# A change to a kernel

A Trainium2 kernel in raw Bass. Each change is traced through the code before it is run; then its result is given, and at the end why.

## The inputs

From the reference program:

~~~python
kernel_name = 'mk_conv_attn_hybrid_d2_conv_nhwc256_r4_432037'
~~~

The reference program's inputs, by name, type and shape:

~~~text
x: float32 [4, 16, 16, 64]
L0_conv_offset_w: float32 [3, 3, 64, 27]
L0_conv_offset_b: float32 [1, 1, 1, 27]
L0_conv_dcn_weight: float32 [64, 64, 3, 3]
L1_attn_w_qkv: float32 [768, 64]
L1_attn_w_out: float32 [64, 256]
L1_attn_b_out: float32 [64]
L1_attn_w1: float32 [256, 64]
L1_attn_wv: float32 [256, 64]
L1_attn_w2: float32 [64, 256]
L1_attn_ln1_g: float32 [64]
L1_attn_ln1_b: float32 [64]
L1_attn_ln2_g: float32 [64]
L1_attn_ln2_b: float32 [64]
L1_ffn_U_i: float32 [64, 64]
L1_ffn_V_i: float32 [64, 64]
L1_ffn_b_i: float32 [64]
L1_ffn_U_f: float32 [64, 64]
L1_ffn_V_f: float32 [64, 64]
L1_ffn_b_f: float32 [64]
L1_ffn_U_c: float32 [64, 64]
L1_ffn_V_c: float32 [64, 64]
L1_ffn_b_c: float32 [64]
L1_ffn_U_o: float32 [64, 64]
L1_ffn_V_o: float32 [64, 64]
L1_ffn_b_o: float32 [64]
~~~

## The kernel

This version passes the check below. Parts that the changes do not touch are left out, as marked.

~~~python
from contextlib import ExitStack
import numpy as np
import concourse.bass as bass
from concourse import mybir
F32 = mybir.dt.float32
BF16 = mybir.dt.bfloat16
ALU = mybir.AluOpType
ACT = mybir.ActivationFunctionType
AX = mybir.AxisListType
P = 128
B, SIDE, C = 4, 16, 64
N = SIDE * SIDE
TAPS = 9
OFFS = 3 * TAPS
OFFS2 = 2 * OFFS
ZC = TAPS * C // 2
HALVES = N // P
NHEADS, HD = 8, 32
HG = NHEADS * HD // P
HPG = NHEADS // HG
DFF = 256
FT = DFF // P
TT = 32
NT = N // TT
STEPS = TT
HC = C // 2
RING = 2 * STEPS
HATS_AT = 3
DISTANCES_AT = 1
SOONER = 3
OM_TILE = 32
BATCH = 3
TOKENS_AT = (4, 7, 10)
CHANNELS_AT = (5, 8, 11)
KEYS_AT = (6, 9)
VALUES_AT = (6, 9)
SLOTS = 2 * BATCH
TURNS = 3
SOON = 2
UNIT_RING = 4
FIRST = -9
EXP_SHIFT = 20.0
HEADS = (11, 19)
FIRST_TILE_FROM = 18
RESIDUALS = 16
PROJECT = 18
SUMMED = 21
WIDEN = 20
GELU = 20
PROJECTED = 19
GATED = 22
PRODUCT = 23
NARROW = 24
NARROWED = 26
STATS = (21, 26, 28)
AGGR = (22, 26, 29)
CENTRED = (24, 27)
SCALED = (25, 28, 30)
CELL_INPUT = 30
CELL_READY = 31
LEAD = 32
OUT_LAG = 2
GN_EPS = LN_EPS = 1e-5
COLS_LOAD = 5632
COLS_GROUPS = 2560
NS_STEP = 780
NS_FILL = 54
MOST = 3 * 512
COLS_EARLY = 512
NS_SCORES, NS_TURN, NS_WEIGH, NS_QUERIES = 570, 300, 320, 580
NS_PROJECT, NS_WIDEN, NS_NARROW, NS_INPUT, NS_PRELOAD, NS_STATES = 430, 545, 420, 140, 600, 210
K_ID, K_PAIR = 0, P
K_BASE = K_PAIR + P
K_GRID = K_BASE + HALVES * TAPS * 2
K_SUM = K_GRID + SIDE
K_END = K_SUM + OFFS2
CW_OW, CW_OB = 0, TAPS * OM_TILE
CW_END = CW_OB + 1
AW_QKV, AW_OUT, AW_W1, AW_WV = 0, 768, 768 + HG * C, 768 + HG * C + DFF
AW_W2 = AW_WV + DFF
AW_BO = AW_W2 + FT * C
AW_END = AW_BO + 1
LW_V, LW_U, LW_END = 0, 3 * C, 6 * C
VEC_BO, VEC_G1, VEC_B1, VEC_G2, VEC_B2 = range(5)
def hybrid_kernel(nc, x_fm2, x_fm, conv_w, dcn_w, attn_w, lstm_w, vecs, consts, out):
    ctx = ExitStack()
    with ctx:
        def sb(name, shape, dt=F32):
            return ctx.enter_context(nc.sbuf_tensor(name, shape, dt))
        def bank(name):
            return ctx.enter_context(nc.psum_tensor(name, [P, 512], F32))
        def sem(name):
            return ctx.enter_context(nc.semaphore(name))
        X2 = sb("X2", [P, 2, N])
        X = sb("X", [C, B, N])
        CW = sb("CW", [P, CW_END])
        DW = sb("DW", [P, TAPS * C])
        AW = sb("AW", [P, AW_END])
        LW = sb("LW", [C + 1, LW_END])
        VEC = sb("VEC", [P, 5, C])
        K = sb("K", [P, K_END])
# ... lines 102 to 105 left out
        OW = CW[:, CW_OW:CW_OB].rearrange("p (t o) -> p t o", t=TAPS)
        OB = CW[:, CW_OB:CW_OB + 1]
# ... lines 108 to 114 left out
        XN = sb("XN", [P, 2, SIDE + 2, SIDE + 2])
        XC = sb("XC", [P, 2, N])
        OM = sb("OM", [P, 2, N])
        POS = sb("POS", [P, 2, HALVES, 2, 2 * TAPS])
        MK = sb("MK", [P, 2, HALVES, 2, TAPS])
        HAT = sb("HAT", [P, B, HALVES, TAPS, 2, SIDE])
        A = sb("A", [P, SLOTS, HALVES, N])
        AT = sb("AT", [P, SLOTS, 2, HALVES, P])
        Z = sb("Z", [P, 2, B, TAPS, C])
        T0F = sb("T0F", [C, B, N])
        T0 = sb("T0", [P, NT, C])
        st0 = sb("st0", [P, B, HALVES, 9])
        mv0 = sb("mv0", [P, B, HALVES, 2])
        rs0 = sb("rs0", [P, B, HALVES])
        T0T = sb("T0T", [P, B, HALVES, C])
        YT = sb("YT", [P, B, HALVES, 2, C])
        Y = sb("Y", [P, NT, C])
        YB = sb("YB", [P, NT, C])
        TB = sb("TB", [P, NT, C])
        YF = sb("YF", [P, B, N])
        KF = sb("KF", [P, HG, B, N])
        V = sb("V", [P, B, HALVES, NHEADS * HD])
        QS = sb("QS", [P, HG, B, TT])
        nmax = sb("nmax", [P, UNIT_RING])
        rinv = sb("rinv", [P, UNIT_RING])
        E = sb("E", [P, UNIT_RING, N])
        ET = sb("ET", [P, UNIT_RING, HALVES, P])
        O = sb("O", [P, HG, TT, B])
        AY = sb("AY", [P, P])
        R1 = sb("R1", [P, C])
        R2 = sb("R2", [P, C])
        X1 = sb("X1", [P, C])
        GE = sb("GE", [P, FT, P])
        FF = sb("FF", [P, FT, P])
        st = sb("st", [P, 3, 9])
        mv = sb("mv", [P, 3, 2])
        rs = sb("rs", [P, 3, 1])
        half_neg = sb("half_neg", [P, NT])
        T1 = sb("T1", [P, NT, C])
        LN3 = sb("LN3", [P, C])
        XT = sb("XT", [C + 1, NT, TT, B])
        VW = sb("VW", [P, 3, C])
        UW = sb("UW", [C + 1, 3, C])
        H = sb("H", [P, RING, B])
        SU = sb("SU", [C, B, 3])
        TO = sb("TO", [C, B])
        OUT = sb("OUT", [P, 2, C])
        FB = sb("FB", [P, 512], BF16)
        banks = [bank(f"bank{i}") for i in range(8)]
        b_misc, b_om, b_omt = banks[0], (banks[1], banks[7]), (banks[2], banks[6])
        b_z = [(banks[i], banks[j]) for i, j in ((3, 4), (5, 6), (0, 1), (3, 4), (5, 3), (6, 7), (5, 3), (6, 7))]
        b_at = [banks[2], banks[0], banks[1]]
        b_cv = banks[4:6]
        b_x, b_y, b_k = banks[3], banks[6], banks[7]
        b_c0, b_c1, b_cs, b_s0, b_s1, b_et, b_pv, b_t = banks
        b_cell = [b_c0, b_c1]
        b_s = [b_s0, b_s1]
        b_s_first = [b_s1, b_c1, b_et, b_s1, b_c1, b_s0, b_pv, b_t]
        b_et_first, b_pv_first, b_pv_last = b_cs, b_c0, b_et
        b_et_last = {5: b_s1, 6: b_c1, 7: b_s0}
        CS = b_cs[C:P, 0:3 * B].rearrange("p (b q) -> p b q", q=3)
        TC = b_cs[C:P, 3 * B:4 * B]
        GT = b_cs[0:C, 0:3 * B].rearrange("p (b q) -> p b q", q=3)
        ld_x, ld_x1, ld_cw, ld_dw, ld_aw, ld_lw, ld_k, ld_v, zeroed, fb_zero, cs_zero = (sem(n) for n in (
            "ld_x", "ld_x1", "ld_cw", "ld_dw", "ld_aw", "ld_lw", "ld_k", "ld_v", "zeroed", "fb_zero", "cs_zero"))
        eps_set = sem("eps_set")
        v_link = sem("v_link")
        gn_sent, gn_avg, gn_var, gn_rs, xn_done, xc_done = (sem(n) for n in (
            "gn_sent", "gn_avg", "gn_var", "gn_rs", "xn_done", "xc_done"))
        om_mm, om_sb, omt_done, mask_act, pos_done, dist, hat_abs, hat_act = (sem(n) for n in (
            "om_mm", "om_sb", "omt_done", "mask_act", "pos_done", "dist", "hat_abs", "hat_act"))
        z_mm, z_sb, a_done, at_mm, at_sb, cv_mm, t0f_done = (sem(n) for n in (
            "z_mm", "z_sb", "a_done", "at_mm", "at_sb", "cv_mm", "t0f_done"))
        t0_mm, t0_sb, ln0_st, ln0_mv, ln0_rs, y_done, yt_mm, yf_done = (sem(n) for n in (
            "t0_mm", "t0_sb", "ln0_st", "ln0_mv", "ln0_rs", "y_done", "yt_mm", "yf_done"))
        t0_moved, y_moved, e_first = sem("t0_moved"), sem("y_moved"), sem("e_first")
        k_mm, k_sb, v_mm, v_sb, yb_done = (sem(n) for n in ("k_mm", "k_sb", "v_mm", "v_sb", "yb_done"))
        q_mm, q_done, s_mm, s_max, e_done, e_inv, e_norm, et_mm, et_sb, pv_mm, o_done = (sem(n) for n in (
            "q_mm", "q_done", "s_mm", "s_max", "e_done", "e_inv", "e_norm", "et_mm", "et_sb", "pv_mm", "o_done"))
        yf_mm, o_early = sem("yf_mm"), sem("o_early")
        y_mm, r_done, ay_done, h_mm, ge_done, ff_done, ff_mm, t_mv, t_rs, t1_done, ln3_done, xt_mm, xt_done = (
            sem(n) for n in ("y_mm", "r_done", "ay_done", "h_mm", "ge_done", "ff_done", "ff_mm", "t_mv",
                             "t_rs", "t1_done", "ln3_done", "xt_mm", "xt_done"))
        centred, x1_done = sem("centred"), sem("x1_done")
        s_neg, gated = sem("s_neg"), sem("gated")
        st_done = sem("st_done")
        lw_done, ig_mm, o_mm, gates, o_gate, u_done, cell, tanh_c, h_done = (sem(n) for n in (
            "lw_done", "ig_mm", "o_mm", "gates", "o_gate", "u_done", "cell", "tanh_c", "h_done"))
        out_mm, out_add, stored = (sem(n) for n in ("out_mm", "out_add", "stored"))
        block = ctx.enter_context(nc.Block())
        GROUPS = [(b, k) for b in range(B) for k in range(TAPS)]
        UNITS = [(hg, b) for hg in range(HG) for b in range(B)]
        NU = len(UNITS)
        LAST = NT * STEPS
        def start(m):
            return m * STEPS - LEAD
        def at(g):
            return [(m, g - start(m)) for m in range(NT) if (FIRST if m else FIRST_TILE_FROM) <= g - start(m) < LEAD]
        def leaving(g):
            m, o = divmod(g - OUT_LAG, STEPS)
            return m - 1 if o == 0 and 1 <= m <= NT else None
        SCORES_AT = [-3] + [2 * u - 1 for u in range(1, NU)]
        EXP_AT = [2 * u for u in range(NU)]
        SUM_AT = [2 * u + 1 for u in range(NU)]
        TURN_AT = [2 * u + 2 for u in range(NU)]
        TURNED_AT = [2 * u + 3 for u in range(NU)]
        WEIGH_AT = [2 * u + 4 for u in range(NU)]
        def queries_at(m):
            return -6 if m == 1 else -9
        EVERY = range(start(0) + FIRST_TILE_FROM, LAST + OUT_LAG + 2)
        def unit(m, u):
            return UNITS[u] if m else (u % HG, u // HG)
        def score_bank(m, u):
            return b_s[u % 2] if m else b_s_first[u]
        def turned_bank(m, u):
            return (b_et if m else b_et_last.get(u, b_et_first))[:, 0:N]
        def sum_of(m, u):
            return score_bank(m, u)[:, N:N + 1]
        def normalised_on_pool(n):
            return n if n <= NU - 2 else max(NU, n) - 2
        def queries_ready(m):
            return B + m
        def gate_out(m, gate, rows, cols):
            half, place = ((0, 0), (0, P), (C, 0))[gate]
            return b_cell[m % 2][half + rows.start:half + rows.stop, place + cols.start:place + cols.stop]
# ... lines 240 to 260 left out
        def _(pool):
# ... lines 262 to 277 left out
            def first_root(b):
                pool.wait_ge(ln0_mv, b + 1)
                nc.gpsimd.tensor_tensor(rs0[:, b, :], mv0[:, b, :, 1], half_neg[:, 0:HALVES], ALU.pow).then_inc(ln0_rs, 1)
            def residuals(m):
                if m == 0:
                    pool.wait_ge(ld_v, 16)
                    pool.wait_ge(y_moved, 16 * B * P // TT)
                nc.gpsimd.tensor_tensor(YB[:, m, :], Y[:, m, :], VEC[:, VEC_BO, :], ALU.add).then_inc(yb_done, 1)
                if m == 0:
                    pool.wait_ge(t0_moved, 16 * B * P // TT)
                nc.gpsimd.tensor_tensor(TB[:, m, :], T0[:, m, :], VEC[:, VEC_B2, :], ALU.add).then_inc(yb_done, 1)
            def inverse_root(m, j):
                i = 3 * m + j + 1
                pool.wait_ge(t_mv, i)
                nc.gpsimd.tensor_tensor(rs[:, j, :], mv[:, j, 1:2], half_neg[:, 0:1], ALU.pow).then_inc(t_rs, 1)
            def normalised(m, u):
                i = NU * m + u
                pool.wait_ge(e_inv, i + 1)
                r = i % UNIT_RING
                nc.gpsimd.tensor_scalar(E[:, r, :], E[:, r, :], rinv[:, r:r + 1], 1.0, ALU.mult, ALU.mult
                                        ).then_inc(e_norm, 1)
# ... lines 299 to 303 left out
            for g in EVERY:
                for m, o in at(g):
                    if m > 0 and o == RESIDUALS:
                        residuals(m)
                    if m > 0 and o in SUM_AT:
                        normalised(m, SUM_AT.index(o))
                    if o in AGGR:
                        inverse_root(m, AGGR.index(o))
        @block.tensor
        def _(pe):
            def fill(cols, idle):
                while cols >= 128:
                    n = min(cols, 512)
                    nc.tensor.matmul(idle[:, 0:n], FB[:, 0:P], FB[:, 0:n], start=True, stop=True)
                    cols -= n
            pe.wait_ge(fb_zero, 1)
            fill(COLS_LOAD, banks[7])
            pe.wait_ge(ld_k, 16)
            pe.wait_ge(gn_sent, 2)
            nc.tensor.matmul(b_misc[:, 0:4], pair, gme[:].rearrange("p j s -> p (j s)"),
                             start=True, stop=True).then_inc(gn_avg, 1)
            fill(COLS_GROUPS, banks[7])
            pe.wait_ge(ld_cw, 16)
            def offsets(j):
                pe.wait_ge(xn_done, j + 1)
                for t in range(TAPS):
                    dy, dx = t // 3, t % 3
                    for h in range(2):
                        r = slice(C * h, C * (h + 1))
                        q = OM_TILE * (2 * h + t % 2)
                        mm = nc.tensor.matmul(b_om[j][q:q + OM_TILE, 0:N].rearrange("p (y x) -> p y x", y=SIDE),
                                              OW[r, t, :], XN[r, j, dy:dy + SIDE, dx:dx + SIDE],
                                              start=(t < 2), stop=(t >= TAPS - 2))
                mm.then_inc(om_mm, 1)
            def offsets_turned(j):
                pe.wait_ge(om_sb, j + 1)
                if j == 1:
                    pe.wait_ge(z_sb, 4)
                for h in range(HALVES):
                    mm = nc.tensor.matmul(b_omt[j][:, OFFS2 * h:OFFS2 * (h + 1)], OM[:, j, P * h:P * (h + 1)], partials,
                                          start=True, stop=True)
                mm.then_inc(omt_done, 1)
            def z(i):
                j, pt, m = i // 4, i // 2 % 2, i % 2
                if i == 3:
                    pe.wait_ge(z_sb, 2)
                elif i == 5:
                    pe.wait_ge(pos_done, 2)
                    pe.wait_ge(mask_act, 2)
                elif i >= 6:
                    pe.wait_ge(z_sb, 2 * (i - 1))
                for h in range(2):
                    r = slice(C * h, C * (h + 1))
                    nc.tensor.matmul(b_z[i][h][:, 0:ZC], XC[r, j, P * pt:P * (pt + 1)], DW[r, ZC * m:ZC * (m + 1)],
                                     start=True, stop=True).then_inc(z_mm, 1)
            offsets(0)
            pe.wait_ge(ld_dw, 16)
            pe.wait_ge(xc_done, 2)
            z(0)
            offsets_turned(0)
            for i in range(1, 4):
                z(i)
            offsets(1)
            def turn(g):
                pe.wait_ge(a_done, g + 1)
                if g == 0:
                    pe.wait_ge(pos_done, 1)
                    pe.wait_ge(mask_act, 1)
                elif g < TURNS:
                    pe.wait_ge(z_sb, 6)
                else:
                    pe.wait_ge(at_sb, g - TURNS + 1)
                for pt in range(2):
                    for h in range(HALVES):
                        q = 2 * pt + h
                        mm = nc.tensor.transpose(b_at[g % TURNS][:, P * q:P * (q + 1)],
                                                 A[:, g % SLOTS, h, P * pt:P * (pt + 1)], ident)
                mm.then_inc(at_mm, 1)
            def gather(g):
                b, k = GROUPS[g]
                pe.wait_ge(at_sb, g + 1)
                if k == 0:
                    pe.wait_ge(z_sb, (8, 14, 16, 16)[b])
                if k == 0 and b >= 2:
                    pe.wait_ge(t0f_done, 2 * (b - 1))
                for pt in range(2):
                    mm = nc.tensor.matmul(b_cv[b % 2][C * pt:C * (pt + 1), 0:N], Z[:, pt, b, k, :],
                                          AT[:, g % SLOTS, pt, :, :], start=(k == 0), stop=(k == TAPS - 1))
                mm.then_inc(cv_mm, 1)
            def tokens(b):
                pe.wait_ge(t0f_done, 2 * (b + 1))
                if b == 0:
                    pe.wait_ge(z_sb, 14)
                else:
                    pe.wait_ge(yf_done, b)
                for h in range(HALVES):
                    mm = nc.tensor.transpose(b_x[:, C * h:C * (h + 1)], T0F[:, b, P * h:P * (h + 1)], ident[0:C, 0:C])
                mm.then_inc(t0_mm, 1)
            def channels(b):
                pe.wait_ge(y_done, b + 1)
                for h in range(HALVES):
                    mm = nc.tensor.transpose(b_x[:, P * h:P * (h + 1)], YT[:, b, h, :, :].rearrange("p d c -> p (d c)"),
                                             ident)
                mm.then_inc(yt_mm, 1)
            def keys_queries(b):
                pe.wait_ge(ld_aw, 16)
                pe.wait_ge(yf_done, b + 1)
                if b == 0:
                    pe.wait_ge(z_sb, 4 * B)
                else:
                    pe.wait_ge(v_sb, 2 * b)
                for hg in range(HG):
                    r = slice(C * hg, C * (hg + 1))
                    nc.tensor.matmul((b_y, b_k)[hg][:, 0:N], AW[r, AW_QKV + 256 + P * hg:AW_QKV + 256 + P * (hg + 1)],
                                     YF[r, b, :], start=True, stop=True).then_inc(k_mm, 1)
                for hg in range(HG):
                    if b == B - 1:
                        mm = nc.tensor.matmul(b_x[:, TT * hg:TT * (hg + 1)], AW[0:C, AW_QKV + P * hg:AW_QKV + P * (hg + 1)],
                                              YF[0:C, b, 0:TT], start=True, stop=True)
                    else:
                        r = slice(C * hg, C * (hg + 1))
                        mm = nc.tensor.matmul((b_y, b_k)[hg][:, N:N + TT], AW[r, AW_QKV + P * hg:AW_QKV + P * (hg + 1)],
                                              YF[r, b, 0:TT], start=True, stop=True)
                mm.then_inc(q_mm, 1)
            def values(b):
                pe.wait_ge(k_sb, 2 * (b + 1))
                pe.wait_ge(q_done, b + 1)
                for h in range(HALVES):
                    r = slice(C * h, C * (h + 1))
                    mm = nc.tensor.matmul((b_y, b_k)[h][:, 0:256], YF[r, b, P * h:P * (h + 1)],
                                          AW[r, AW_QKV + 512:AW_QKV + 768], start=True, stop=True)
                mm.then_inc(v_mm, 1)
            def queries(m):
                pe.wait_ge(et_sb, NU * m)
                pe.wait_ge(r_done, 2 * m - 1)
                for hg in range(HG):
                    mm = nc.tensor.matmul(b_et[:, P * hg:P * (hg + 1)], AW[0:C, AW_QKV + P * hg:AW_QKV + P * (hg + 1)],
                                          YF[0:C, :, TT * m:TT * (m + 1)], start=True, stop=True)
                mm.then_inc(q_mm, 1)
            def scores(m, u):
                hg, b = unit(m, u)
                i = NU * m + u
                if m == 0:
                    pe.wait_ge(k_sb, 2 * (b + 1))
                    pe.wait_ge(q_done, b + 1)
                elif u == 0:
                    pe.wait_ge(q_done, queries_ready(m))
                if i == 0:
                    pe.wait_ge(t0f_done, 2 * (B - 1))
                elif i == 1:
                    pe.wait_ge(at_sb, len(GROUPS))
                elif i == 2:
                    pe.wait_ge(t0f_done, 2 * B)
                elif m == 0 and i <= 4:
                    pe.wait_ge(e_inv, i - 2)
                elif m == 0:
                    pe.wait_ge((q_done, v_sb, v_sb)[i - 5], (B, 2 * B, 2 * B)[i - 5])
                else:
                    pe.wait_ge(e_inv, i - 1)
                for h in range(HPG):
                    r = slice(HD * h, HD * (h + 1))
                    mm = nc.tensor.matmul(score_bank(m, u)[r, 0:N], QS[r, hg, b, :], KF[r, hg, b, :], start=True, stop=True)
                mm.then_inc(s_mm, 1)
            def turn_probs(m, u):
                i = NU * m + u
                if m >= 1 and u == 0:
                    pe.wait_ge(q_done, queries_ready(m))
                elif m == 0 and i >= 5:
                    pe.wait_ge(e_inv, i - 1)
                elif i >= 1:
                    pe.wait_ge(et_sb, i)
                if m == 0 and u >= NU - 2:
                    pe.wait_ge(e_first, u - (NU - 2) + 1)
                else:
                    pe.wait_ge(e_norm, normalised_on_pool(i + 1))
                for h in range(HALVES):
                    mm = nc.tensor.transpose(turned_bank(m, u)[:, P * h:P * (h + 1)],
                                             E[:, i % UNIT_RING, P * h:P * (h + 1)], ident)
                mm.then_inc(et_mm, 1)
            def weigh(m, u):
                hg, b = unit(m, u)
                i = NU * m + u
                pe.wait_ge(et_sb, i + 1)
                if m == 0:
                    pe.wait_ge(v_sb, 2 * (b + 1))
                if u == 0 and m >= 1:
                    pe.wait_ge(ff_done, m)
                if u == B and m >= 1:
                    pe.wait_ge(o_done, HG * m + 1)
                dst = b_pv if m else b_pv_last if b >= B // 2 else b_pv_first
                if m == 0 and u == NU // 2:
                    pe.wait_ge(e_inv, 3)
                for half in range(HALVES):
                    for h in range(HPG):
                        r = slice(HD * h, HD * (h + 1))
                        c = slice(P * hg + HD * h, P * hg + HD * (h + 1))
                        mm = nc.tensor.matmul(dst[r, P * hg + TT * b:P * hg + TT * (b + 1)],
                                              V[:, b, half, c], ET[:, i % UNIT_RING, half, TT * h:TT * (h + 1)],
                                              start=(half == 0), stop=(half == HALVES - 1), skip_group_check=True)
                mm.then_inc(pv_mm, 1)
            for j in range(len(GROUPS) // BATCH):
                for g in range(BATCH * j, BATCH * (j + 1)):
                    turn(g)
                if j in TOKENS_AT:
                    tokens(TOKENS_AT.index(j))
                if j in KEYS_AT:
                    keys_queries(KEYS_AT.index(j))
                if j == 1:
                    offsets_turned(1)
                if j >= 1:
                    for g in range(BATCH * (j - 1), BATCH * j):
                        gather(g)
                if 1 <= j <= 4:
                    z(3 + j)
                if j in CHANNELS_AT[:-1]:
                    channels(CHANNELS_AT.index(j))
                if j in VALUES_AT:
                    values(VALUES_AT.index(j))
            channels(2)
            for g in range(len(GROUPS) - BATCH, len(GROUPS)):
                gather(g)
            keys_queries(2)
            tokens(3)
            scores(0, 0)
            scores(0, 1)
            values(2)
            scores(0, 2)
            fill(COLS_EARLY, b_pv_first)
            channels(3)
            fill(COLS_EARLY, b_pv_first)
            keys_queries(3)
            turn_probs(0, 0)
            scores(0, 3)
            turn_probs(0, 1)
            weigh(0, 0)
            values(3)
            scores(0, 4)
            turn_probs(0, 2)
            weigh(0, 1)
            scores(0, 5)
            turn_probs(0, 3)
            weigh(0, 2)
            scores(0, 6)
            scores(0, 7)
            turn_probs(0, 4)
            weigh(0, 3)
            pe.wait_ge(e_inv, 5)
            fill(COLS_EARLY, b_et_last[6])
            turn_probs(0, 5)
            turn_probs(0, 6)
            weigh(0, 4)
            turn_probs(0, 7)
            weigh(0, 5)
            weigh(0, 6)
            weigh(0, 7)
            def project_turned(m, hg):
                pe.wait_ge(o_done, HG * m + hg + 1)
                if m == 0:
                    pe.wait_ge(o_early, 1)
                if hg == 0 and m >= 1:
                    pe.wait_ge(xt_done, m)
                if hg == 0 and m >= 2:
                    pe.wait_ge(out_add, m - 1)
                mm = nc.tensor.matmul(b_t[0:C, 0:P], AW[:, AW_OUT + C * hg:AW_OUT + C * (hg + 1)],
                                      O[:, hg, :, :].rearrange("p t b -> p (t b)"), start=(hg == 0), stop=(hg == HG - 1),
                                      skip_group_check=True)
                if hg == HG - 1:
                    mm.then_inc(yf_mm, 1)
            def project(m, hg):
                pe.wait_ge(o_done, HG * m + hg + 1)
                mm = nc.tensor.matmul(b_et[:, 0:C], O[:, hg, :, :].rearrange("p t b -> p (t b)"),
                                      AW[:, AW_OUT + C * hg:AW_OUT + C * (hg + 1)], start=(hg == 0), stop=(hg == HG - 1),
                                      skip_group_check=True)
                if hg == HG - 1:
                    mm.then_inc(y_mm, 1)
            def widen(m, part):
                dst = (b_t, b_pv)[part]
                pe.wait_ge(ay_done, m + 1)
                for j in range(FT):
                    w = AW_W1 + P * (FT * part + j)
                    mm = nc.tensor.matmul(dst[:, P * j:P * (j + 1)], AW[:, w:w + P], AY[:], start=True, stop=True)
                mm.then_inc(h_mm, 1)
            def narrow(m):
                pe.wait_ge(ff_done, m + 1)
                for j in range(FT):
                    mm = nc.tensor.matmul(b_t[:, 0:C], FF[:, j, :], AW[:, AW_W2 + C * j:AW_W2 + C * (j + 1)],
                                          start=(j == 0), stop=(j == FT - 1))
                mm.then_inc(ff_mm, 1)
            def turn_input(m):
                pe.wait_ge(ln3_done, m + 1)
                nc.tensor.transpose(b_t[0:C, 0:P], LN3[:], ident).then_inc(xt_mm, 1)
            def turn_states(m):
                pe.wait_ge(h_done, STEPS * (m + 1))
                pe.wait_ge(xt_done, min(m + 2, NT))
                r = slice(STEPS * (m % 2), STEPS * (m % 2) + STEPS)
                nc.tensor.transpose(b_t[:, 0:C], H[0:C, r, :].rearrange("p s b -> p (s b)"), ident[0:C, 0:C]
                                    ).then_inc(out_mm, 1)
            def preloaded(m, gate, steps, start):
                return nc.tensor.matmul(gate_out(m, gate, slice(0, C), slice(B * steps.start, B * steps.stop)),
                                        UW[:, gate, :], XT[:, m, steps, :].rearrange("p s b -> p (s b)"), start=start,
                                        stop=True, skip_group_check=True)
# ... lines 605 to 616 left out
            def preload_rest():
                pe.wait_ge(gates, 1)
                for gate in range(3):
                    if gate == 2:
                        pe.wait_ge(o_gate, 1)
                    preloaded(0, gate, slice(SOON, STEPS), False)
            def planned(g):
                ns = 0
                for m, o in at(g):
                    ns += NS_QUERIES * (o == queries_at(m)) + NS_SCORES * (o in SCORES_AT) + NS_WEIGH * (o in WEIGH_AT)
                    ns += NS_TURN * (o in TURN_AT) + NS_PROJECT * (o in (PROJECT, PROJECT + 1)) + NS_PROJECT // 2 * (o == PROJECT + 2)
                    ns += NS_WIDEN * (o in (WIDEN, WIDEN + 1)) + NS_NARROW * (o == NARROW)
                    ns += NS_INPUT * (o == CELL_INPUT) + NS_PRELOAD * (o == CELL_READY)
                return ns + NS_STATES * (leaving(g) is not None)
            def beside(g):
                for m, o in at(g):
# ... lines 633 to 638 left out
                    if m > 0 and o in SCORES_AT:
                        scores(m, SCORES_AT.index(o))
                    if m > 0 and o in WEIGH_AT:
                        weigh(m, WEIGH_AT.index(o))
                    if m > 0 and o in TURN_AT:
                        turn_probs(m, TURN_AT.index(o))
                    if o == PROJECT:
                        project_turned(m, 0)
# ... lines 647 to 659 left out
            def gate_sums(m, s, gate):
                for r in (slice(0, HC), slice(HC, C)):
                    mm = nc.tensor.matmul(gate_out(m, gate, r, slice(B * s, B * (s + 1))), VW[0:C, gate, r],
                                          H[0:C, (STEPS * m + s - 1) % RING, :], start=False, stop=True,
                                          skip_group_check=True)
                return mm
            for g in EVERY:
                if 0 <= g < LAST:
# ... lines 668 to 680 left out
                    fill(cols, idle)
                elif start(0) + PROJECT + 2 < g < start(0) + CELL_INPUT:
                    fill(COLS_EARLY if g < start(0) + NARROWED or g >= start(0) + CELL_INPUT - 2 else MOST, b_cell[1])
                beside(g)
        @block.scalar
        def _(act):
# ... lines 687 to 695 left out
            def z_out(i, h):
                j, pt, m = i // 4, i // 2 % 2, i % 2
                act.wait_ge(z_mm, 2 * i + h + 1)
                nc.scalar.copy(Z[:, pt, 2 * j + h, :, :].rearrange("p k f -> p (k f)")[:, ZC * m:ZC * (m + 1)],
                               b_z[i][h][:, 0:ZC]).then_inc(z_sb, 1)
            def masks(j):
                act.wait_ge(pos_done, j + 1)
                nc.scalar.activation(MK[:, j, :, :, :],
                                     b_omt[j][:, 0:HALVES * OFFS2].rearrange("p (h b o) -> p h b o", h=HALVES, b=2)
                                     [:, :, :, 2 * TAPS:OFFS], ACT.Tanh, scale=0.5).then_inc(mask_act, 1)
            def hats_abs(b, taps, n):
                v = HAT[:, b, :, taps, :, :].rearrange("p h k d v -> p h (k d v)")
                act.wait_ge(dist, n)
                nc.scalar.activation(v, v, ACT.Abs).then_inc(hat_abs, 1)
            def hats_relu(b, taps, n):
                v = HAT[:, b, :, taps, :, :].rearrange("p h k d v -> p h (k d v)")
                act.wait_ge(hat_abs, n)
                nc.scalar.activation(v, v, ACT.Relu, bias=1.0, scale=-1.0).then_inc(hat_act, 1)
# ... lines 714 to 719 left out
            z_out(1, 0)
            hats_abs(0, slice(0, SOONER), 1)
            hats_relu(0, slice(0, SOONER), 1)
            z_out(1, 1)
            hats_abs(0, slice(SOONER, TAPS), 2)
            hats_relu(0, slice(SOONER, TAPS), 2)
            for i in (2, 3):
                for h in range(2):
                    z_out(i, h)
            def tokens_out(b):
                act.wait_ge(t0_mm, b + 1)
                act.wait_ge(ln0_st, b + 1)
                nc.scalar.copy(T0T[:, b, :, :].rearrange("p h c -> p (h c)"), b_x[:, 0:P]).then_inc(t0_sb, 1)
            def channels_out(b):
                act.wait_ge(yt_mm, b + 1)
                nc.scalar.copy(YF[:, b, :], b_x[:, 0:N]).then_inc(yf_done, 1)
            def keys_out(b):
                for hg in range(HG if b < B - 1 else 1):
                    act.wait_ge(k_mm, 2 * b + hg + 1)
                    if hg == 0 and b < B - 1:
                        act.wait_ge(q_done, b + 1)
                    nc.scalar.copy(KF[:, hg, b, :], (b_y, b_k)[hg][:, 0:N]).then_inc(k_sb, 1)
            def values_out(b):
                act.wait_ge(v_mm, b + 1)
                for h in range(HALVES if b < B - 2 else 1):
                    nc.scalar.copy(V[:, b, h, :], (b_y, b_k)[h][:, 0:256]).then_inc(v_sb, 1)
            def exponents(m, u):
                i = NU * m + u
                act.wait_ge(s_max, i + 1)
                if i >= UNIT_RING:
                    act.wait_ge(et_mm, i - UNIT_RING + 1)
                r = i % UNIT_RING
                nc.scalar.activation(E[:, r, :], score_bank(m, u)[:, 0:N], ACT.Sigmoid, bias=nmax[:, r:r + 1],
                                     accum_out=sum_of(m, u)).then_inc(e_done, 1)
            def turned(m, u):
                i = NU * m + u
                act.wait_ge(et_mm, i + 1)
                if i >= UNIT_RING:
                    act.wait_ge(pv_mm, i - UNIT_RING + 1)
                nc.scalar.copy(ET[:, i % UNIT_RING, :, :].rearrange("p h q -> p (h q)"), turned_bank(m, u)
                               ).then_inc(et_sb, 1)
            for g, (b, k) in enumerate(GROUPS):
                if g == 4 * BATCH:
                    z_out(6, 0)
                    z_out(6, 1)
                if k == HATS_AT and 1 <= b < B - 1:
                    hats_abs(b + 1, slice(0, TAPS), b + 3)
                if k == HATS_AT + 2 and 1 <= b < B - 1:
                    hats_relu(b + 1, slice(0, TAPS), b + 3)
                act.wait_ge(at_mm, g + 1)
                if g >= SLOTS:
                    act.wait_ge(cv_mm, g - SLOTS + 1)
                nc.scalar.copy(AT[:, g % SLOTS, :, :, :].rearrange("p a h q -> p (a h q)"), b_at[g % TURNS][:]
                               ).then_inc(at_sb, 1)
                j = g // BATCH
                if j in (2, 3, 5) and g % BATCH < 2:
                    z_out(2 + j, g % BATCH)
                if g == 2 * BATCH - 1:
                    hats_abs(1, slice(0, TAPS), 3)
                    hats_relu(1, slice(0, TAPS), 3)
                    masks(1)
                if g % BATCH == BATCH - 1:
                    if j in TOKENS_AT:
                        tokens_out(TOKENS_AT.index(j))
                    if j in CHANNELS_AT:
                        channels_out(CHANNELS_AT.index(j))
                    if j in KEYS_AT:
                        keys_out(KEYS_AT.index(j))
                    if j in VALUES_AT:
                        values_out(VALUES_AT.index(j))
            keys_out(2)
            tokens_out(3)
            exponents(0, 0)
            exponents(0, 1)
            values_out(2)
            channels_out(3)
            keys_out(3)
            exponents(0, 2)
            turned(0, 0)
            turned(0, 1)
            exponents(0, 3)
            values_out(3)
            turned(0, 2)
            exponents(0, 4)
            turned(0, 3)
            for u in range(5, NU):
                exponents(0, u)
            for u in range(4, NU):
                turned(0, u)
            def queries_out(m):
                act.wait_ge(q_mm, B + m)
                act.wait_ge(s_mm, NU * m)
                nc.scalar.mul(QS[:].rearrange("p g b t -> p (g b t)"), b_et[:, 0:2 * P], HD ** -0.5).then_inc(q_done, 1)
            def gelu(m):
                act.wait_ge(h_mm, 2 * m + 1)
                ge = GE[:].rearrange("p j q -> p (j q)")
                nc.scalar.activation(ge, b_t[:, 0:FT * P], ACT.Erf, scale=2 ** -0.5).then_inc(ge_done, 1)
            act.wait_ge(zeroed, 7)
            for g in EVERY:
                if 0 <= g < LAST:
                    m, s = divmod(g, STEPS)
                    act.wait_ge(ig_mm, g + 1)
                    nc.scalar.activation(GT[:, :, 1:3].rearrange("p b g -> p g b"),
                                         b_cell[m % 2][0:C, 0:2 * P].rearrange("p (g s b) -> p g s b", g=2, b=B)[:, :, s, :],
                                         ACT.Tanh).then_inc(gates, 1)
                    act.wait_ge(o_mm, g + 1)
                    nc.scalar.activation(TO[:], gate_out(m, 2, slice(0, C), slice(B * s, B * (s + 1))), ACT.Tanh
                                         ).then_inc(o_gate, 1)
                    act.wait_ge(cell, g + 1)
                    nc.scalar.activation(TC, CS[:, :, 2], ACT.Tanh, scale=0.5).then_inc(tanh_c, 1)
                for m, o in at(g):
                    if m > 0 and o == queries_at(m) + 1:
                        queries_out(m)
                    if m > 0 and o in EXP_AT:
                        exponents(m, EXP_AT.index(o))
                    if m > 0 and o in TURNED_AT:
                        turned(m, TURNED_AT.index(o))
                    if o == PROJECTED:
                        act.wait_ge(yf_mm, m + 1)
                        nc.scalar.activation(AY[0:C, :], b_t[0:C, 0:P], ACT.Identity, bias=AW[0:C, AW_BO:AW_BO + 1]
# ... lines 840 to 843 left out
        def _(dve):
            def link(ins, n=[0]):
                n[0] += 1
                ins.then_inc(v_link, 1)
                dve.wait_ge(v_link, n[0])
# ... lines 849 to 875 left out
            def offsets_out():
                dve.wait_ge(ld_cw, 16)
                dve.wait_ge(om_mm, 2)
                nc.vector.tensor_scalar(OM[:, 1, :], b_om[1][:, 0:N], OB, None, ALU.add).then_inc(om_sb, 1)
            def positions(j):
                dve.wait_ge(omt_done, j + 1)
                src = b_omt[j][:, 0:HALVES * OFFS2].rearrange("p (h b o) -> p h b o", h=HALVES, b=2)[:, :, :, 0:2 * TAPS]
                nc.vector.tensor_tensor(POS[:, j, :, :, :], src, base[:, :, None, :].to_broadcast([P, HALVES, 2, 2 * TAPS]),
                                        ALU.add).then_inc(pos_done, 1)
                dve.wait_ge(pos_done, j + 1)
                pos = POS[:, j, :, :, :].rearrange("p h b o -> p (h b o)")
                link(nc.vector.tensor_scalar(pos, pos, 0.0, float(SIDE + 1), ALU.max, ALU.min))
            def mask_scaled(j):
                dve.wait_ge(mask_act, j + 1)
                mk = MK[:, j, :, :, :].rearrange("p h b k -> p (h b k)")
                link(nc.vector.tensor_scalar(mk, mk, 0.5, 0.5, ALU.mult, ALU.add))
            def distances(b, taps):
                pos = POS[:, b // 2, :, b % 2, 2 * taps.start:2 * taps.stop]
                to = [P, HALVES, 2 * (taps.stop - taps.start), SIDE]
                nc.vector.tensor_tensor(HAT[:, b, :, taps, :, :].rearrange("p h k d v -> p h (k d) v"),
                                        pos[:, :, :, None].to_broadcast(to),
                                        grid[:, None, None, :].to_broadcast(to), ALU.subtract).then_inc(dist, 1)
            def masked(b, taps, n):
                dve.wait_ge(hat_act, n)
                v = HAT[:, b, :, taps, 0, :]
                m = MK[:, b // 2, :, b % 2, taps]
                link(nc.vector.tensor_tensor(v, v, m[:, :, :, None].to_broadcast([P, HALVES, taps.stop - taps.start, SIDE]),
                                             ALU.mult))
            def sampled(b):
                dve.wait_ge(cv_mm, TAPS * (b + 1))
                if b == 0:
                    dve.wait_ge(ld_x1, 16)
                low, high = (b_cv[b % 2][C * i:C * (i + 1), 0:N] for i in range(2))
                nc.vector.tensor_tensor(T0F[:, b, :], low, X[:, b, :], ALU.add).then_inc(t0f_done, 1)
                dve.wait_ge(t0f_done, 2 * b + 1)
                nc.vector.tensor_tensor(T0F[:, b, :], high, T0F[:, b, :], ALU.add).then_inc(t0f_done, 1)
            def token_stats(b):
                dve.wait_ge(t0_mm, b + 1)
                for h in range(HALVES):
                    ins = nc.vector.bn_stats(st0[:, b, h, 0:6], b_x[:, C * h:C * (h + 1)])
                ins.then_inc(ln0_st, 1)
                dve.wait_ge(ln0_st, b + 1)
                for h in range(HALVES):
                    ins = nc.vector.bn_aggr(mv0[:, b, h, :], st0[:, b, h, :])
                ins.then_inc(ln0_mv, 1)
            def token_norm(b):
                dve.wait_ge(ln0_rs, b + 1)
                dve.wait_ge(t0_sb, b + 1)
                for h in range(HALVES):
                    ins = nc.vector.tensor_scalar(YT[:, b, h, :, :], T0T[:, b, h, None, :].to_broadcast([P, 2, C]),
                                                  mv0[:, b, h, 0:1], rs0[:, b, h:h + 1], ALU.subtract, ALU.mult)
                ins.then_inc(y_done, 1)
            def first_queries(b):
                dve.wait_ge(q_mm, b + 1)
                if b == B - 1:
                    ins = nc.vector.tensor_scalar(QS[:, :, b, :], b_x[:, 0:HG * TT].rearrange("p (g t) -> p g t", g=HG),
                                                  HD ** -0.5, None, ALU.mult)
                else:
                    for hg in range(HG):
                        ins = nc.vector.tensor_scalar(QS[:, hg, b, :], (b_y, b_k)[hg][:, N:N + TT], HD ** -0.5, None,
                                                      ALU.mult)
                ins.then_inc(q_done, 1)
            def last_keys():
                dve.wait_ge(k_mm, 2 * B)
                nc.vector.tensor_copy(KF[:, 1, B - 1, :], b_k[:, 0:N]).then_inc(k_sb, 1)
            def second_values(b):
                dve.wait_ge(v_mm, b + 1)
                nc.vector.tensor_copy(V[:, b, 1, :], b_k[:, 0:256]).then_inc(v_sb, 1)
            def largest(m, u):
                i = NU * m + u
                dve.wait_ge(s_mm, i + 1)
                r = i % UNIT_RING
                nc.vector.tensor_reduce(nmax[:, r:r + 1], score_bank(m, u)[:, 0:N], AX.X, ALU.max, negate=True
                                        ).then_inc(s_neg, 1)
            def shifted(m, u):
                i = NU * m + u
                dve.wait_ge(s_neg, i + 1)
                r = i % UNIT_RING
                nc.vector.tensor_scalar(nmax[:, r:r + 1], nmax[:, r:r + 1], EXP_SHIFT, None, ALU.subtract
                                        ).then_inc(s_max, 1)
            def inverse_sum(m, u):
                i = NU * m + u
                dve.wait_ge(e_done, i + 1)
                if i >= UNIT_RING:
                    dve.wait_ge(e_norm, normalised_on_pool(i - UNIT_RING + 1))
                r = i % UNIT_RING
                nc.vector.reciprocal(rinv[:, r:r + 1], sum_of(m, u)).then_inc(e_inv, 1)
            def normalised(u):
                dve.wait_ge(e_inv, u + 1)
                r = u % UNIT_RING
                nc.vector.tensor_scalar(E[:, r, :], E[:, r, :], rinv[:, r:r + 1], None, ALU.mult).then_inc(e_first, 1)
            positions(0)
            distances(0, slice(0, SOONER))
            distances(0, slice(SOONER, TAPS))
            mask_scaled(0)
            for g, (b, k) in enumerate(GROUPS):
                if k == 0:
                    masked(b, slice(0, TAPS if b else SOONER), b + 2 if b else 1)
                elif g == SOONER - 1:
                    masked(b, slice(SOONER, TAPS), 2)
                if g == SOONER:
                    distances(1, slice(0, TAPS))
                elif g == SOONER + 1:
                    offsets_out()
                elif g == 2 * SOONER:
                    positions(1)
                elif g == TAPS:
                    mask_scaled(1)
                elif k == DISTANCES_AT and 1 <= b < B - 1:
                    distances(b + 1, slice(0, TAPS))
                if g >= SLOTS:
                    dve.wait_ge(at_mm, g - SLOTS + 1)
                sh = [P, HALVES, SIDE, SIDE]
                nc.vector.tensor_tensor(A[:, g % SLOTS, :, :].rearrange("p h (y x) -> p h y x", y=SIDE),
                                        HAT[:, b, :, k, 0, :, None].to_broadcast(sh),
                                        HAT[:, b, :, k, 1, None, :].to_broadcast(sh), ALU.mult).then_inc(a_done, 1)
                j, last = divmod(g, BATCH)
                if last == BATCH - 1 and j - 1 in KEYS_AT:
                    first_queries(KEYS_AT.index(j - 1))
                if last == BATCH - 1 and j in TOKENS_AT:
                    sampled(TOKENS_AT.index(j))
                if last == 1 and j in CHANNELS_AT:
                    token_stats(CHANNELS_AT.index(j))
                if last == 0 and j - 2 in TOKENS_AT:
                    token_norm(TOKENS_AT.index(j - 2))
            def heads_of(images, src, units):
                dve.wait_ge(pv_mm, units)
                return nc.vector.tensor_copy(O[:, :, :, images],
                                             src[:, 0:HG * P].rearrange("p (g b t) -> p g t b", g=HG, b=B)[:, :, :, images])
            token_norm(2)
            sampled(3)
            first_queries(2)
            token_stats(3)
            largest(0, 0)
            shifted(0, 0)
            largest(0, 1)
            shifted(0, 1)
            token_norm(3)
            second_values(2)
            inverse_sum(0, 0)
            inverse_sum(0, 1)
            largest(0, 2)
            shifted(0, 2)
            last_keys()
            first_queries(3)
            inverse_sum(0, 2)
            largest(0, 3)
            shifted(0, 3)
            second_values(3)
            inverse_sum(0, 3)
            for u in range(4, NU):
                largest(0, u)
                shifted(0, u)
                if u >= 5:
                    inverse_sum(0, u - 1)
            normalised(6)
            inverse_sum(0, 7)
            normalised(7)
            heads_of(slice(0, B // 2), b_pv_first, NU // 2).then_inc(o_early, 1)
            heads_of(slice(B // 2, B), b_pv_last, NU).then_inc(o_done, HG)
            def heads_out(m, hg):
                dve.wait_ge(pv_mm, NU * m + B * (hg + 1))
                dve.wait_ge(y_mm, m)
                nc.vector.tensor_copy(O[:, hg, :, :].rearrange("p t b -> p b t"),
                                      b_pv[:, P * hg:P * (hg + 1)].rearrange("p (b t) -> p b t", b=B)).then_inc(o_done, 1)
            def norm_stats(m, j, src):
                nc.vector.bn_stats(st[:, j, 0:6], src).then_inc(st_done, 1)
            def norm_aggr(m, j):
                dve.wait_ge(st_done, 3 * m + j + 1)
                nc.vector.bn_aggr(mv[:, j, :], st[:, j, :]).then_inc(t_mv, 1)
            def norm_apply(m, j, dst, src):
                dve.wait_ge(t_rs, 3 * m + j + 1)
                return nc.vector.tensor_scalar(dst, src, mv[:, j, 0:1], rs[:, j, :], ALU.subtract, ALU.mult)
            def centre(m, j, r, gain):
                dve.wait_ge(t_mv, 3 * m + j + 1)
                nc.vector.scalar_tensor_tensor(out=r, in0=r, scalar=mv[:, j, 0:1], in1=VEC[:, gain, :],
                                               op0=ALU.subtract, op1=ALU.mult).then_inc(centred, 1)
            def scale(m, j, dst, r, bias):
                dve.wait_ge(centred, 2 * m + j + 1)
                dve.wait_ge(t_rs, 3 * m + j + 1)
                return nc.vector.scalar_tensor_tensor(out=dst, in0=r, scalar=rs[:, j, :], in1=bias,
                                                      op0=ALU.mult, op1=ALU.add)
            def beside_gates(g):
                for m, o in at(g):
# ... lines 1060 to 1063 left out
                    if m > 0 and o in EXP_AT:
                        largest(m, EXP_AT.index(o))
                    if m > 0 and o in HEADS:
                        heads_out(m, HEADS.index(o))
                    if o == SUMMED:
                        dve.wait_ge(y_mm, m + 1)
# ... lines 1070 to 1115 left out
            def beside_tanh(g):
                for m, o in at(g):
                    if m > 0 and o in SUM_AT:
                        inverse_sum(m, SUM_AT.index(o))
                    if m > 0 and o in EXP_AT:
                        shifted(m, EXP_AT.index(o))
                    if o == STATS[0]:
                        dve.wait_ge(r_done, 2 * m + 1)
# ... lines 1124 to 1207 left out
def kernel(**inputs):
# ... lines 1209 to 1212 left out
    args = [nc.dram_tensor(f"in_{n}", a.shape, F32, kind="ExternalInput").ap() for n, a in arrays.items()]
    out = nc.dram_tensor("out_0_dram", (NT, P, C), F32, kind="ExternalOutput").ap()
# ... lines 1215 to 1219 left out
~~~

## The check

Each version is built for the chip and then run in the instruction-level simulator with its race detector on. The run must end, and the outputs must be finite and agree with the reference within bounds. A version can fail by a data race, a semaphore race, a deadlock, NaN or inf, wrong values, a read of memory that it has not written, or a refusal by the build. The simulator fills memory that was never written with NaN and refuses most reads of bytes that still belong to an earlier tile. The race detector takes semaphore waits and drains, with what follows from them, as order. Queue order serves between TensorE's matmuls and transposes, except in the row-tile case below; on another engine it does not order a compute instruction's write after an earlier compute instruction's read, whatever the distance. It also counts as data races, when nothing orders them, two engines on one PSUM bank and 32-partition quadrant, reads included; two matmuls from different row tiles of one tiling mode into one bank and quadrant; and two Pool instructions in which different Q7 cores both read or both write the same 16 partitions, the cores being counted from each operand's start partition. A wait on an engine's compute instruction covers its earlier compute instructions. Most reads of SBUF or PSUM bytes last written under another tensor's name are refused, padding included.

## Change 1, to the kernel above

~~~diff
--- before.py
+++ after.py
@@ -29,11 +29,11 @@
 DISTANCES_AT = 1
 SOONER = 3
 OM_TILE = 32
-BATCH = 3
-TOKENS_AT = (4, 7, 10)
-CHANNELS_AT = (5, 8, 11)
-KEYS_AT = (6, 9)
-VALUES_AT = (6, 9)
+BATCH = 4
+TOKENS_AT = (4, 6, 8)
+CHANNELS_AT = (5, 7)
+KEYS_AT = (5, 7)
+VALUES_AT = (6, 8)
 SLOTS = 2 * BATCH
 TURNS = 3
 SOON = 2
@@ -162,7 +162,7 @@
         FB = sb("FB", [P, 512], BF16)
         banks = [bank(f"bank{i}") for i in range(8)]
         b_misc, b_om, b_omt = banks[0], (banks[1], banks[7]), (banks[2], banks[6])
-        b_z = [(banks[i], banks[j]) for i, j in ((3, 4), (5, 6), (0, 1), (3, 4), (5, 3), (6, 7), (5, 3), (6, 7))]
+        b_z = [(banks[i], banks[j]) for i, j in ((3, 4), (5, 6), (0, 1), (3, 4), (5, 3), (6, 7), (7, 3), (6, 7))]
         b_at = [banks[2], banks[0], banks[1]]
         b_cv = banks[4:6]
         b_x, b_y, b_k = banks[3], banks[6], banks[7]
@@ -351,7 +351,7 @@
                     pe.wait_ge(pos_done, 2)
                     pe.wait_ge(mask_act, 2)
                 elif i >= 6:
-                    pe.wait_ge(z_sb, 2 * (i - 1))
+                    pe.wait_ge(z_sb, 2 * i)
                 for h in range(2):
                     r = slice(C * h, C * (h + 1))
                     nc.tensor.matmul(b_z[i][h][:, 0:ZC], XC[r, j, P * pt:P * (pt + 1)], DW[r, ZC * m:ZC * (m + 1)],
@@ -506,19 +506,19 @@
                     turn(g)
                 if j in TOKENS_AT:
                     tokens(TOKENS_AT.index(j))
-                if j in KEYS_AT:
-                    keys_queries(KEYS_AT.index(j))
+                if j in CHANNELS_AT:
+                    channels(CHANNELS_AT.index(j))
+                if j in VALUES_AT:
+                    values(VALUES_AT.index(j))
                 if j == 1:
                     offsets_turned(1)
                 if j >= 1:
                     for g in range(BATCH * (j - 1), BATCH * j):
                         gather(g)
+                if j in KEYS_AT:
+                    keys_queries(KEYS_AT.index(j))
                 if 1 <= j <= 4:
                     z(3 + j)
-                if j in CHANNELS_AT[:-1]:
-                    channels(CHANNELS_AT.index(j))
-                if j in VALUES_AT:
-                    values(VALUES_AT.index(j))
             channels(2)
             for g in range(len(GROUPS) - BATCH, len(GROUPS)):
                 gather(g)
@@ -774,9 +774,10 @@
                 j = g // BATCH
                 if j in (2, 3, 5) and g % BATCH < 2:
                     z_out(2 + j, g % BATCH)
-                if g == 2 * BATCH - 1:
+                if g == BATCH:
                     hats_abs(1, slice(0, TAPS), 3)
                     hats_relu(1, slice(0, TAPS), 3)
+                if g == 2 * BATCH - 1:
                     masks(1)
                 if g % BATCH == BATCH - 1:
                     if j in TOKENS_AT:
@@ -787,6 +788,7 @@
                         keys_out(KEYS_AT.index(j))
                     if j in VALUES_AT:
                         values_out(VALUES_AT.index(j))
+            channels_out(2)
             keys_out(2)
             tokens_out(3)
             exponents(0, 0)
@@ -977,9 +979,9 @@
                     distances(1, slice(0, TAPS))
                 elif g == SOONER + 1:
                     offsets_out()
-                elif g == 2 * SOONER:
+                elif g == 2 * BATCH:
                     positions(1)
-                elif g == TAPS:
+                elif g == 3 * BATCH:
                     mask_scaled(1)
                 elif k == DISTANCES_AT and 1 <= b < B - 1:
                     distances(b + 1, slice(0, TAPS))
@@ -990,18 +992,21 @@
                                         HAT[:, b, :, k, 0, :, None].to_broadcast(sh),
                                         HAT[:, b, :, k, 1, None, :].to_broadcast(sh), ALU.mult).then_inc(a_done, 1)
                 j, last = divmod(g, BATCH)
-                if last == BATCH - 1 and j - 1 in KEYS_AT:
-                    first_queries(KEYS_AT.index(j - 1))
-                if last == BATCH - 1 and j in TOKENS_AT:
-                    sampled(TOKENS_AT.index(j))
-                if last == 1 and j in CHANNELS_AT:
-                    token_stats(CHANNELS_AT.index(j))
-                if last == 0 and j - 2 in TOKENS_AT:
+                if last == 2 and j - 1 in TOKENS_AT:
+                    sampled(TOKENS_AT.index(j - 1))
+                if last == 2 and j - 2 in TOKENS_AT:
+                    token_stats(TOKENS_AT.index(j - 2))
+                if last == 3 and j - 2 in TOKENS_AT:
                     token_norm(TOKENS_AT.index(j - 2))
+                if last == 3 and j - 2 in KEYS_AT:
+                    first_queries(KEYS_AT.index(j - 2))
             def heads_of(images, src, units):
                 dve.wait_ge(pv_mm, units)
                 return nc.vector.tensor_copy(O[:, :, :, images],
                                              src[:, 0:HG * P].rearrange("p (g b t) -> p g t b", g=HG, b=B)[:, :, :, images])
+            sampled(2)
+            first_queries(1)
+            token_stats(2)
             token_norm(2)
             sampled(3)
             first_queries(2)
~~~

### Trace

1. The hunks, in order.
 - Constants: `BATCH` 3→4, so `SLOTS` is 8 (A and AT grow), with new `TOKENS_AT`, `CHANNELS_AT`, `KEYS_AT` and `VALUES_AT`.
 - `b_z`: entry 6 goes from banks (5,3) to (7,3).
 - `z(i)`: for i≥6 the wait goes from `2 * (i - 1)` to `2 * i` on `z_sb`.
 - PE loop: `channels` and `values` move before the gathers, and `keys_queries` after them; `z(3 + j)` stays after the gathers.
 - Act loop: `hats_abs(1)`/`hats_relu(1)` at g==4, `masks(1)` at g==7.
 - Act tail: `channels_out(2)` is added.
 - DVE: `positions(1)` at g==8, `mask_scaled(1)` at g==12.
 - DVE: `sampled`, `token_stats`, `token_norm` and `first_queries` get new places; `sampled(2)`, `first_queries(1)` and `token_stats(2)` are added after the loop.

2. Space. A is 8·2·256·4 = 16384 bytes a partition, and AT is the same. Growth is 4096 bytes each, 8 KiB together. The large printed tensors (Z 18432, HAT 9216, KF and V 8192 each, and the rest) come to about 150 KiB, far below the roughly 208 KiB usable.

3. Batch arithmetic. `len(GROUPS)` is 36, so j runs 0..8. The loop gathers 0..31, and the tail `range(32, 36)` gathers the rest. Every group is turned and gathered once.

4. A and AT slots. For g≥8 DVE waits `at_mm >= g-7`, which is the turn of group g-8 that read the same A slot. Act waits `cv_mm >= g-7`, which is the gather that read the same AT slot. Both follow `SLOTS` and hold.

5. Act's hats at g==4. `hats_abs(1, ..., 3)` waits `dist >= 3`. DVE makes two distances before its loop and `distances(1)` at g==3, so the third comes before A of group 3. The wait is met.

6. Positions and masks of pair 1. `offsets_out` runs at DVE g==4. PE's `offsets_turned(1)` at j=1 waits `om_sb >= 2` and `z_sb >= 4`. DVE's `positions(1)` at g==8 waits `omt_done >= 2`. For j=1 PE needs A only up to group 7, which DVE has issued by then. Act's `masks(1)` at g==7 waits `pos_done >= 2`, and `mask_scaled(1)` at g==12 waits `mask_act >= 2`. `distances(2)` falls at g=10, after `positions(1)`. No cycle here, and no elif branch clashes (3, 4, 8, 10, 12, 19).

7. z(4) at j=1 writes banks 5 and 3. Does it overrun z(3) in bank 3? `gather(0)`, issued before it, waits `z_sb >= 8`, so all outputs of z(0)..z(3) have been copied. z(5) at j=2 writes banks 6 and 7. Its waits `pos_done >= 2` and `mask_act >= 2` cover the readers of bank 6, and `om_sb >= 2` has already covered bank 7. Both close.

8. j=3 on PE by hand. Turns 12..15 come first: turn(15) waits `at_sb >= 13`. Act's copy 12 needs `cv_mm >= 5`, and gathers 0..7 were issued in j=1 and j=2. Act copies z(4) at g=8,9 and z(5) at g=12,13, both already issued. The turns pass. No tokens, channels, values or offsets occur at j=3.

9. Next come gathers `range(8, 12)`. gather(8) is image 0, k=8, and only needs `at_sb >= 9`. gather(9) is `GROUPS[9]` = (1, 0), so k==0 and it executes `pe.wait_ge(z_sb, (8, 14, 16, 16)[b])`, that is `z_sb >= 14`. Which z has been issued by then?

10. `z_sb` rises by one in each `z_out(i, h)`, two for each i, and the total of 16 for eight i agrees with the 16 that gather waits for at b=2. Before gather(9), PE has issued z(0)..z(3) ahead of the loop, z(4) at j=1 and z(5) at j=2. That allows at most 12. Reaching 14 needs both `z_out(6, h)`, which wait `z_mm >= 13` and `14`, the two halves of z(6).

11. z(6) is `z(3 + j)` at j=3, placed after the gather loop of the same j. So PE stands at gather(9) waiting for a count that only its own later z(6) can produce. Under the old `BATCH = 3`, gather(9) belonged to j=4 and z(6) at j=3 came earlier, so the same 14 could be reached. The diff does not touch that tuple.

12. Can another increment supply the missing two? Could the unprinted Act start (lines 714 to 719) raise the count early? The waits `z_sb >= 2` for i==3 and `>= 12` for i==6, and the final `4 * B` = 16, all require two per z with none spare. An extra increment would contradict the passing count. The new wait of z(6), `z_sb >= 12`, could itself be met, but the instruction is never reached.

13. The other engines stop behind it. At its g==16 Act calls `z_out(6, 0)`, waiting `z_mm >= 13` where only 12 exist. DVE can go on through `sampled(0)` at g=22, since `cv_mm >= 9` was reached, and A(23) since `at_mm` is 16. A(24) then needs `at_mm >= 17`, turn(16), which PE never issues. No engine can release PE.

14. The later places, briefly. tokens(2) at j=8 waits `t0f_done >= 6` from `sampled(2)` after DVE's loop; A of group 35 needs only `at_mm >= 28`, so that alone is no cycle. z(6) in bank 7 follows z(5) there, which `z_sb >= 12` covers. Neither is reached.

15. Weighing. The printed places before the stall close with waits, so no race was found ahead of it. The stall at gather(9) is certain on every schedule, because wait and producer stand in the wrong order on one in-order queue. The forecast is a deadlock.

Verdict before the run: it deadlocks (chance of passing: 3 in 100).

### Result

The version deadlocked.

~~~text
DeadlockException: Deadlock detected!
simulate(): machine quiescent with 57 timeline(s) still parked — deadlock:
  core 0 I-141: parked on SemWait { wait: SyncWait { sync_type: semaphore, id: 137, ant_name: Some("ln0_mv"), wait_mode: sem_ge_imm, wait_value: Some(1), wait_reg: None }, receive_overhead_ns: 35 }
  core 0 I-4656: parked on SemWait { wait: SyncWait { sync_type: semaphore, id: 127, ant_name: Some("z_mm"), wait_mode: sem_ge_imm, wait_value: Some(13), wait_reg: None }, receive_overhead_ns: 8 }
[cut]
~~~

## Trying a fix

Steps 9 to 11 found it. The visible part of the cut message shows Act parked on `z_mm` 13, z(6)'s first half, and Pool on `ln0_mv` 1. Bank 5 now last serves z(4), so `gather(9)` needs only `z_sb >= 10`, which also covers image 1.

~~~diff
--- before.py
+++ after.py
@@ -384,5 +384,5 @@
                 pe.wait_ge(at_sb, g + 1)
                 if k == 0:
-                    pe.wait_ge(z_sb, (8, 14, 16, 16)[b])
+                    pe.wait_ge(z_sb, (8, 10, 16, 16)[b])
                 if k == 0 and b >= 2:
                     pe.wait_ge(t0f_done, 2 * (b - 1))
~~~

Act copies z(4) at g=8 and 9, so gather(9) passes and z(6) follows. Image 1's Z comes from z(0) to z(3), and tokens(0) keeps 14 for bank 3. The later waits close by hand: `tokens_out(0)` needs DVE's g=26, whose `at_mm >= 19` is met; `keys_out(0)` needs g=31, whose 24 is met. The left-out Pool and DMA lines remain the chief risk. Chance of passing: 88 in 100.

The patched version passed the check.

The run ends without deadlock, race or wrong values; the patched version was not run on a chip. The patch cures the fault and keeps the whole change. "needs only `z_sb >= 10`" is one too many: bank 5 holds just the first half of z(4), whose copy brings 9, and image 1 is complete at 8. The extra count is harmless. The forecast named the left-out Pool and DMA lines as a risk, and the run shows no fault from them.

## Why change 1 failed

A wait on an in-order queue can be met only by increments that do not depend on a later instruction of that queue. For `z_sb` at `gather(9)` these are the copies of the z matmuls that PE has issued before it. With four groups a batch `gather(9)` stands at j=3 ahead of z(6), so the count stops at 12. The count in `gather` protects image 1's part of Z and the bank that `gather` overwrites. With three groups a batch, `gather(9)` stood at j=4, behind z(6) at j=3, so 14 was reachable, and it also covered entry 6 of `b_z`, then in bank 5.

The order of waits comes from the code, and a chip running the failing version would hang as well (not run).

The trace in hindsight. The forecast of a deadlock was right, and steps 9 to 11 decided it. Step 13 also holds: `sampled(0)` is reached at g=22, while `token_stats(0)` falls at g=26, beyond the stop at A(24), which explains the parked wait on `ln0_mv`. Step 12 argued about the left-out start of Act from counts in printed lines, and the stall shows that no spare increments brought the count to 14. The later places in step 14 were reached only by the patched version, which passed the check.

To carry over. When a batch size or the order of calls on an in-order queue changes, recompute for each hard-coded semaphore count which producers have been issued before that wait, and whether the bank or data it protected is still the same.
